# Graph network layers alternating with top-2 mixture-of-experts feed-forward blocks

A Trainium2 kernel in raw Bass, and a series of changes to it. Each change is traced through the code, then its result is given.

The kernel keeps 256 rows of 512 features in `X` and passes them through graph stages (edge counting, diffusion, weighted aggregation, smoothing) and expert stages named `F0`, `F1` and onwards. Each engine runs its own program: the tensor engine writes products into eight PSUM banks of `PS`, the vector and scalar engines move them out, GpSimd computes inverse standard deviations and constants, and the sync engine loads weights. In `F0` the eight experts run one after another: tokens are gathered through one-hot matrices, sent through two matmuls with a Gelu between, and scattered back, while the edge one-hots are accumulated in the `TR` banks. Banks are shared between purposes, so `SMALL` and `HID0` both start at bank 4, and `HID` and `YB` at bank 6. Named semaphores give the order between engines, and `at` shifts a wait by the increments that earlier stages made.

## The inputs

The reference program's inputs, by name, type and shape:

~~~text
x: float32 [256, 512]
src: int32 [4096]
dst: int32 [4096]
edge_weight: float32 [4096]
L0_gnn_W: float32 [512, 512]
L0_gnn_b: float32 [512]
L0_gnn_diffusion_weights: float32 [4]
L0_ffn_gw1: float32 [512, 256]
L0_ffn_gb1: float32 [256]
L0_ffn_gw2: float32 [256, 8]
L0_ffn_gb2: float32 [8]
L0_ffn_we1: float32 [8, 512, 1024]
L0_ffn_be1: float32 [8, 1024]
L0_ffn_we2: float32 [8, 1024, 512]
L0_ffn_be2: float32 [8, 512]
L1_gnn_weight: float32 [512, 512]
L1_gnn_bias: float32 [512]
L1_ffn_Wr: float32 [8, 512]
L1_ffn_W1: float32 [8, 64, 512]
L1_ffn_W2: float32 [8, 512, 64]
L2_gnn_alpha: float32 [1]
L2_gnn_beta: float32 [1]
L2_gnn_sigma: float32 [1]
L2_ffn_Wg: float32 [512, 16]
L2_ffn_bg: float32 [16]
L2_ffn_We: float32 [16, 512, 512]
L2_ffn_be: float32 [16, 512]
L3_gnn_W: float32 [512, 1024]
L3_gnn_b: float32 [512]
L3_ffn_Wr: float32 [512, 8]
L3_ffn_br: float32 [8]
L3_ffn_W1: float32 [8, 512, 64]
L3_ffn_b1: float32 [8, 64]
L3_ffn_W2: float32 [8, 64, 512]
L3_ffn_b2: float32 [8, 512]
~~~

## The kernel

This version passes the check below. Parts that the changes do not touch are left out, as marked.

~~~python
from contextlib import ExitStack
import concourse.bass as bass
from concourse import mybir
ALU = mybir.AluOpType
ACT = mybir.ActivationFunctionType
F32 = mybir.dt.float32
F32R = mybir.dt.float32r
BF16 = mybir.dt.bfloat16
I32 = mybir.dt.int32
U32 = mybir.dt.uint32
AX_X = mybir.AxisListType.X
P = 128
N = 256
NT = N // P
D = 512
DC = D // P
EDGES = 4096
EC = EDGES // P
EU = 4
HU = 8
EXPERTS = 8
H0 = 1024
HC = H0 // P
LN_EPS = 1e-5
NORM_FLOOR = 1e-12
DIFFUSION_STEPS = 3
SMOOTH_STEPS = 10
GATES2 = 16
def build(nc, x, src, dst, edge_weight, L0_gnn_W, L0_gnn_b, L0_gnn_diffusion_weights, L0_ffn_gw1, L0_ffn_gb1,
# ... lines 30 to 33 left out
    with ExitStack() as ctx:
        def sb(name, shape, dt=F32):
            return ctx.enter_context(nc.sbuf_tensor(name, shape, dt))
        sems = {}
        def sig(name):
            if name not in sems:
                sems[name] = ctx.enter_context(nc.semaphore(name))
            return sems[name]
# ... lines 42 to 44 left out
        GIVEN = {
# ... lines 46 to 55 left out
        def at(stage, name, n):
            given = GIVEN[name]
            return sig(name), n + sum(k for s, k in given.items() if every.index(s) < every.index(stage))
        X = sb("X", [P, NT, D])
# ... lines 60 to 176 left out
        PS = ctx.enter_context(nc.psum_tensor("PS", [P, 8, 512], F32))
        TR, OUT, SMALL, HID0, HID = 0, 2, 4, 4, 6
        YB, GB = 6, 7
# ... lines 180 to 182 left out
            def load(to, of, name):
                sp.dma_start(to, of).then_inc(sig(name), 16)
            def load_expert(e, u):
                load(we1_ring[u], L0_ffn_we1[bass.ds(e, 1)].rearrange("a (c p) n -> p (a c) n", p=P), f"ld_we1_slot{u}")
                load(we2_ring[u], L0_ffn_we2[bass.ds(e, 1)].rearrange("a (k p) n -> p (a k) n", p=P), f"ld_we2_slot{u}")
# ... lines 188 to 246 left out
        def _(pool):
            g = nc.gpsimd
            g.iota(iota[:], [[1, N]], base=0, channel_multiplier=0,
                   allow_small_or_imprecise_dtypes=True).then_inc(sig("const_iota"), 1)
            g.memset(ident[:], 0.0).then_inc(sig("pool_fill"), 1)
            g.memset(ones[:], 1.0).then_inc(sig("pool_fill"), 1)
            g.memset(neg_half[:], -0.5).then_inc(sig("pool_fill"), 1)
# ... lines 254 to 256 left out
            def inverse_std(s):
                for t in range(NT):
                    pool.wait_ge(*at(s, "var", t + 1))
                    g.tensor_scalar(rstd[:, t:t + 1], mv[:, t, 1:2], LN_EPS, None, ALU.add).then_inc(sig("var_eps"), 1)
                    pool.wait_ge(sig("var_eps"), NT * every.index(s) + t + 1)
                    g.tensor_tensor(rstd[:, t:t + 1], rstd[:, t:t + 1], neg_half[:, t:t + 1],
                                    ALU.pow).then_inc(sig("rstd"), 1)
# ... lines 264 to 266 left out
            g.memset(ones_b[:], 1.0).then_inc(sig("const_upto"), 1)
            g.memset(before[:], 0.0).then_inc(sig("const_upto"), 1)
            pool.wait_ge(sig("const_upto"), 1)
            g.affine_select(out=upto[:], in_=ones_b[:], compare_op=ALU.is_ge, fill=0.0, base=0,
# ... lines 271 to 292 left out
        def _(dve):
            v = nc.vector
            own = [0]
            def done(ins):
                own[0] += 1
                ins.then_inc(sig("dve_own"), 1)
                dve.wait_ge(sig("dve_own"), own[0])
            def row_stats(t):
                done(v.bn_stats(bn[:, t, :], X[:, t, :]))
                v.bn_aggr(mv[:, t, :], bn[:, t, :]).then_inc(sig("var"), 1)
            def normalise(s, t):
                dve.wait_ge(*at(s, "rstd", t + 1))
                v.tensor_scalar(xn[:, t, :], X[:, t, :], mv[:, t, 0:1], rstd[:, t:t + 1],
                                ALU.subtract, ALU.mult).then_inc(sig("xn"), 1)
            def norm_tile(s, t):
                row_stats(t)
                normalise(s, t)
            def top2(s, t, bias, softmax_of_two):
# ... lines 311 to 341 left out
                v.tensor_tensor(cw[:, t, :], cwa[:, t, :], cwb[:, t, :], ALU.add).then_inc(sig("cw"), 1)
            def take_cwT(s, t):
                dve.wait_ge(*at(s, "cwT_ps", t + 1))
                v.tensor_copy(cwT[:, t * P:(t + 1) * P], PS[0:EXPERTS, SMALL + t, 0:P]).then_inc(sig("cwT"), 1)
            def take_support(s):
                dve.wait_ge(*at(s, "supT_ps", 1))
                v.tensor_copy(supT[:, 0:2, :], PS[:, TR, :]).then_inc(sig("supT0"), 1)
            dve.wait_ge(sig("ld_edges"), 32)
            dve.wait_ge(sig("const_iota"), 1)
# ... lines 351 to 354 left out
            def one_hots(i):
                for u in range(HU):
                    v.tensor_scalar(hot_s8[:, bass.ds(i, 1), u], iota[:], ends8[:, 0, bass.ds(i, 1), u], None,
                                    ALU.is_equal)
                    v.tensor_scalar(hot_d8[:, bass.ds(i, 1), u], iota[:], ends8[:, 1, bass.ds(i, 1), u], None,
                                    ALU.is_equal).then_inc(sig("hot"), 1)
# ... lines 361 to 369 left out
            for t in range(NT):
                dve.wait_ge(sig("G0_h"), t + 1)
                v.tensor_tensor(cur[:, t, :], PS[:, OUT + t, :], b0_b[:], ALU.add).then_inc(sig("G0_cur"), 1)
            dve.wait_ge(sig("counted"), 1)
            for t in range(NT):
# ... lines 375 to 383 left out
            for t in range(NT):
                v.tensor_tensor(adj[:, t, t * P:(t + 1) * P], adj[:, t, t * P:(t + 1) * P], ident[:],
                                ALU.add).then_inc(sig("adj"), 1)
            done(v.tensor_scalar(adj_inv[:], adj_sum[:], 1.0, 1.0, ALU.add, ALU.max))
# ... lines 388 to 390 left out
            for t in range(NT):
                v.tensor_scalar(acc[:, t, :], cur[:, t, :], diff_w[:, 0:1], None, ALU.mult)
                ins = v.tensor_scalar(poly[:, t, :], adj[:, t, :], diff_w[:, 1:2], None, ALU.mult)
            done(ins)
            for k in range(2, DIFFUSION_STEPS + 1):
                for t in range(NT):
                    dve.wait_ge(sig("G0_power"), NT * (k - 2) + t + 1)
                    power = PS[:, (TR, HID)[k % 2] + t, 0:N]
                    if k < DIFFUSION_STEPS:
                        v.tensor_scalar((scaled, scaled2)[(k - 1) % 2][:, t, :], power, adj_inv[:, t:t + 1], None,
                                        ALU.mult).then_inc(sig("G0_scaled"), 1)
                for t in range(NT):
                    ins = v.scalar_tensor_tensor(poly[:, t, :], in0=PS[:, (TR, HID)[k % 2] + t, 0:N],
                                                 scalar=diff_w[:, k:k + 1], in1=poly[:, t, :], op0=ALU.mult, op1=ALU.add)
                    if k == DIFFUSION_STEPS:
                        ins.then_inc(sig("G0_poly"), 1)
                if k < DIFFUSION_STEPS:
                    done(ins)
            for t in range(NT):
                dve.wait_ge(sig("G0_step"), t + 1)
                done(v.scalar_tensor_tensor(acc[:, t, :], in0=PS[:, OUT + t, :], scalar=adj_inv[:, t:t + 1],
                                            in1=acc[:, t, :], op0=ALU.mult, op1=ALU.add))
                done(v.scalar_tensor_tensor(X[:, t, :], in0=acc[:, t, :], scalar=0.0, in1=X[:, t, :],
                                            op0=ALU.max, op1=ALU.add))
                norm_tile("F0", t)
            dve.wait_ge(sig("bias_ps"), 1)
            v.tensor_copy(bias_cols[:], PS[:, 7, 256:326]).then_inc(sig("bias_cols"), 1)
            dve.wait_ge(sig("ld_gate0"), 48)
            dve.wait_ge(sig("const_iota"), 2)
            for t in range(NT):
                top2("F0", t, gb2_b, True)
            dve.wait_ge(sig("F0_place"), 1)
            place = PS[:, GB, 0:NT * EXPERTS].rearrange("p (t e) -> p t e", t=NT)
            done(v.tensor_tensor(slot[:], place, chosen[:], ALU.mult))
            v.tensor_scalar(before[:, 0, 4:4 + EXPERTS], PS[:, GB, 2 * EXPERTS:3 * EXPERTS], float(P), None, ALU.is_gt)
            done(v.tensor_scalar(slot[:], slot[:], -1.0, None, ALU.add))
            def pick_tokens(e):
                for t in range(NT):
                    ins = v.tensor_scalar(pickT[:, t, :], iota[:, 0:P], slot[:, t, bass.ds(e, 1)], None, ALU.is_equal)
                ins.then_inc(sig("F0_pickT"), 1)
            pick_tokens(0)
            for t in range(NT):
                take_cwT("F0", t)
            v.tensor_copy(plan[:, 0, :], before[:, 0, 4:4 + EXPERTS])
            done(v.tensor_tensor(before[:, 1, 4:4 + EXPERTS], before[:, 0, 3:3 + EXPERTS],
                                 before[:, 0, 2:2 + EXPERTS], ALU.add))
            for k in range(1, 3):
                done(v.tensor_tensor(before[:, k + 1, 4:4 + EXPERTS], before[:, k, 4:4 + EXPERTS],
                                     before[:, k, 4 - 2 ** k:4 - 2 ** k + EXPERTS], ALU.add))
            v.tensor_copy(plan[:, 1, :], before[:, 3, 4:4 + EXPERTS]).then_inc(sig("F0_plan"), 1)
            dve.wait_ge(sig("ld_ew"), 16)
            done(v.tensor_copy(ew_hi[:], ew[:]))
            done(v.tensor_tensor(ew_lo[:], ew[:], ew_hi[:].bitcast(F32), ALU.subtract))
            ends = edge_f[:].rearrange("p s (g u) -> p s g u", u=EU)
            hi = ew_hi[:].bitcast(F32).rearrange("p (g u) -> p g u", u=EU)
            lo = ew_lo[:].rearrange("p (g u) -> p g u", u=EU)
            def weighted(g):
                for u in range(EU):
                    v.tensor_scalar(hot_sr[:, u, :], iota[:], ends[:, 0, bass.ds(g, 1), u], None, ALU.is_equal)
                    v.tensor_scalar(hot_dw[:, u, 0:N], iota[:], ends[:, 1, bass.ds(g, 1), u],
                                    hi[:, bass.ds(g, 1), u], ALU.is_equal, ALU.mult)
                    v.tensor_scalar(hot_dw[:, u, N:2 * N], iota[:], ends[:, 1, bass.ds(g, 1), u],
                                    lo[:, bass.ds(g, 1), u], ALU.is_equal, ALU.mult).then_inc(sig("hotw"), 1)
            weighted(0)
            dve.wait_ge(sig("F0_plan"), 1)
            def add_block(e):
                for t in range(NT):
                    ins = v.scalar_tensor_tensor(X[:, t, :], in0=PS[:, OUT + t, :], scalar=cw[:, t, bass.ds(e, 1)],
                                                 in1=X[:, t, :], op0=ALU.mult, op1=ALU.add)
                return ins
            def add_expert(e):
                dve.wait_ge(sig("F0_scattered"), e + 1)
                dve.wait_ge(sig("F0_added"), e + 1)
                add_block(e).then_inc(sig("F0_added"), 1)
            def expert(e, first=False, last=False):
                second = dve.value_load(plan[0:1, 0, bass.ds(e, 1)], min_val=0, max_val=1)
                s = dve.value_load(plan[0:1, 1, bass.ds(e, 1)], min_val=0, max_val=EXPERTS)
                if not last:
                    dve.wait_ge(sig("F0_gath_ps"), e * 2 + 2)
                    pick_tokens(e + 1)
                if not first:
                    add_expert(e - 1)
                else:
                    for t in range(NT):
                        dve.wait_ge(*at("F0", "out", t + 1))
                        ins = v.tensor_tensor(X[:, t, :], PS[:, OUT + t, :], X[:, t, :], ALU.add)
                    ins.then_inc(sig("F0_added"), 1)
                dve.wait_ge(sig("F0_y"), e + 1)
                dve.wait_ge(sig("F0_y_hi"), e + 1)
                v.tensor_tensor(y_lo[:], PS[:, YB, :], y_hi[:].bitcast(F32), ALU.subtract).then_inc(sig("F0_y_lo"), 1)
                with dve.If(second > 0):
                    for t in range(NT):
                        ins = v.tensor_scalar(pickT2[:, t, :], iota[:, P:2 * P], slot[:, t, bass.ds(e, 1)], None,
                                              ALU.is_equal)
# ... lines 485 to 490 left out
                if not last:
                    dve.wait_ge(sig("hotw_used"), e * EU + EU)
                    weighted(e + 1)
            expert(0, first=True)
            with dve.Fori(1, EXPERTS - 1) as i:
                expert(i)
            expert(EXPERTS - 1, last=True)
            dve.wait_ge(sig("hotw_used"), EC)
            for t in range(NT):
                ins = v.tensor_copy(wgt[:, t, :], PS[:, TR + t, 0:N])
            done(ins)
            for t in range(NT):
                v.tensor_tensor(wgt[:, t, :], PS[:, TR + t, N:2 * N], wgt[:, t, :], ALU.add).then_inc(sig("wgt"), 1)
            add_expert(EXPERTS - 1)
            dve.wait_ge(sig("F0_added"), EXPERTS + 1)
# ... lines 506 to 521 left out
            for t in range(NT):
                dve.wait_ge(*at("G1", "out", t + 1))
                done(v.tensor_tensor(X[:, t, :], PS[:, OUT + t, :], X[:, t, :], ALU.add))
                norm_tile("F1", t)
            def small_experts(s, bias):
                top2(s, 0, bias, False)
                take_cwT(s, 0)
                top2(s, 1, bias, False)
                for t in range(NT):
                    if t:
                        take_cwT(s, t)
                    dve.wait_ge(*at(s, "spread", t + 1))
                    dve.wait_ge(*at(s, "act", t + 1))
                    hidden = wide[:, t * DC:(t + 1) * DC, 0:P]
                    v.tensor_tensor(hidden, hidden, PS[:, TR + t, :].rearrange("p (k n) -> p k n", k=DC),
                                    ALU.mult).then_inc(sig("hid"), 1)
            small_experts("F1", None)
            dve.wait_ge(sig("G2_exps"), 2)
            done(v.tensor_scalar(sc[:, 3:4], sc[:, 2:3], 0.25, None, ALU.mult))
            for t in range(NT):
                dve.wait_ge(*at("F1", "out", t + 1))
                done(v.tensor_tensor(X[:, t, :], PS[:, OUT + t, :], X[:, t, :], ALU.add))
                norm_tile("G2", t)
            dve.wait_ge(*at("G2", "xn", NT))
            for t in range(NT):
                v.tensor_tensor_reduce(out=cur[:, t, :], in0=xn[:, t, :], in1=xn[:, t, :], scale=1.0, scalar=0.0,
                                       op0=ALU.mult, op1=ALU.add, accum_out=sm[:, t:t + 1]).then_inc(sig("G2_sumsq"), 1)
            dve.wait_ge(sig("G2_rnorm"), 1)
            for t in range(NT):
                v.tensor_scalar(norm_diag[:, t, :], ident[:], rs[:, t:t + 1], None, ALU.mult).then_inc(sig("G2_norm_diag"), 1)
            dve.wait_ge(sig("G2_cross_ps"), 1)
            dve.wait_ge(sig("const_mask"), 1 + NT)
# ... lines 554 to 556 left out
            for t in range(NT):
                dve.wait_ge(sig("G2_sim"), t + 1)
                v.scalar_tensor_tensor(sim[:, t, :], in0=PS[:, OUT + t, 0:N], scalar=rs[:, t:t + 1], in1=cross[:, t, :],
                                       op0=ALU.mult, op1=ALU.mult).then_inc(sig("G2_masked"), 1)
            for t in range(NT):
# ... lines 562 to 566 left out
            for t in range(NT):
                v.tensor_tensor(loop[:, t, t * P:(t + 1) * P], loop[:, t, t * P:(t + 1) * P], ident[:],
                                ALU.add).then_inc(sig("G2_loop"), 1)
                ins = v.tensor_tensor(loopT[:, t, t * P:(t + 1) * P], loopT[:, t, t * P:(t + 1) * P], ident[:], ALU.add)
                ins.then_inc(sig("G2_loopT"), 1)
            done(v.tensor_scalar(norm[:], norm[:], sc[:, 0:1], sc[:, 0:1], ALU.mult, ALU.add))
# ... lines 573 to 638 left out
            for t in range(NT):
                dve.wait_ge(*at("F3", "out", t + 1))
                v.tensor_tensor(X[:, t, :], PS[:, OUT + t, :], X[:, t, :], ALU.add).then_inc(sig("X_final"), 1)
        @block.scalar
        def _(act):
            a = nc.scalar
            def take_transposed(s, t):
                act.wait_ge(*at(s, "xT", t + 1))
                of = PS[:, TR:TR + 2, :].rearrange("p b (c n) -> p (b c) n", c=2)[:, :, t * P:(t + 1) * P]
                a.activation(xnT[:, :, t * P:(t + 1) * P], of, ACT.Copy).then_inc(sig("xnT"), 1)
            def router_exp(s, t, softmax_of_two=False):
                act.wait_ge(*at(s, "neg_m", t + 1))
                a.activation(ex[:, t, 0:EXPERTS], lg[:, t, 0:EXPERTS], ACT.Exp, bias=neg_m[:, t:t + 1],
                             accum_out=sm[:, t:t + 1]).then_inc(sig("exp"), 1)
                if softmax_of_two:
                    act.wait_ge(sig("F0_gap"), t + 1)
                    a.activation(gap[:, t:t + 1], gap[:, t:t + 1], ACT.Exp).then_inc(sig("F0_gap_exp"), 1)
            def take_support(s):
                act.wait_ge(*at(s, "supT_ps", 2))
                a.activation(supT[:, 2:4, :], PS[:, TR + 1, :], ACT.Copy).then_inc(sig("supT1"), 1)
            def activate(s, t, func, bias):
                act.wait_ge(*at(s, "hidden", t + 1))
                if bias:
                    for k in range(DC):
                        ins = a.activation(wide[:, t * DC + k, 0:P], PS[:, HID + t, k * P:(k + 1) * P], func,
                                           bias=bias_cols[:, 66 + k:67 + k])
                else:
                    ins = a.activation(wide[:, t * DC:(t + 1) * DC, 0:P],
                                       PS[:, HID + t, :].rearrange("p (k n) -> p k n", k=DC), func)
                ins.then_inc(sig("act"), 1)
            for t in range(NT):
                take_transposed("G0", t)
            for c in range(DC):
                act.wait_ge(sig("wT_ps"), c + 1)
                a.activation(w1T[:, c, :], PS[:, 6 + c % 2, :], ACT.Copy).then_inc(sig("w1T"), 1)
            for t in range(NT):
                take_transposed("F0", t)
                if t == 0:
                    act.wait_ge(sig("bias_cols"), 1)
                act.wait_ge(sig("F0_gate"), t + 1)
                for j in range(NT):
                    a.activation(wide[:, j, t * P:(t + 1) * P], PS[:, 6, (t * NT + j) * P:(t * NT + j + 1) * P], ACT.Relu,
                                 bias=bias_cols[:, 64 + j:65 + j]).then_inc(sig("F0_gate_act"), 1)
            for t in range(NT):
                router_exp("F0", t, True)
# ... lines 684 to 686 left out
            def take_gathered(e, u):
                act.wait_ge(sig("F0_gath_ps"), e * 2 + 1)
                a.activation(put[:, u, :], PS[:, YB, 0:N], ACT.Copy).then_inc(sig("F0_gath"), 1)
                act.wait_ge(sig("F0_gath_ps"), e * 2 + 2)
                a.activation(gathT, gb, ACT.Copy).then_inc(sig("F0_gath"), 1)
# ... lines 692 to 695 left out
                def gelu(k, bias, name):
                    a.activation(hid0[:, k, :], PS[:, HID0 + k // 4, (k % 4) * P:(k % 4 + 1) * P], ACT.Gelu,
                                 bias=bias).then_inc(sig(name), 1)
# ... lines 699 to 725 left out
            for c in range(DC):
                act.wait_ge(sig("wT_ps"), DC + c + 1)
                a.activation(w2T[:, c, :], PS[:, 4 + c % 2, :], ACT.Copy).then_inc(sig("w2T"), 1)
            take_support("G1")
# ... lines 730 to 743 left out
            def take_w3T(k):
                act.wait_ge(sig("w3T_ps"), k + 1)
                a.activation(w3T[:, k, :], PS[:, 4 + k % 4, :], ACT.Copy).then_inc(sig("w3T"), 1)
# ... lines 747 to 765 left out
        def _(pe):
            mm = nc.tensor.matmul
            turn = nc.tensor.transpose
            def transposes(s, t):
                pe.wait_ge(*at(s, "xn", t + 1))
                if t:
                    pe.wait_ge(*at(s, "xnT", t))
                for c in range(DC):
                    ins = turn(PS[:, TR + c // 2, (c % 2) * N + t * P:(c % 2) * N + (t + 1) * P],
                               xn[:, t, c * P:(c + 1) * P], ident[:])
                ins.then_inc(sig("xT"), 1)
            def xnT_ready(s, t):
                pe.wait_ge(*at(s, "xnT", t + 1))
            def project(t, lhsT, w, name="out", more=False, first=True):
                for c in range(DC):
                    ins = mm(PS[:, OUT + t, :], lhsT(c, t), w[:, c, :], start=first and c == 0,
                             stop=not more and c == DC - 1)
                if not more:
                    ins.then_inc(sig(name), 1)
            def of_xnT(c, t):
                return xnT[:, c, t * P:(t + 1) * P]
            def of_supT(c, t):
                return supT[:, c, t * P:(t + 1) * P]
            def of_wide(c, t):
                return wide[:, t * DC + c, 0:P]
            def logits(t, lhsT, w, chunks):
                for c in range(chunks):
                    ins = mm(PS[:, SMALL + t, 0:EXPERTS], lhsT(c, t), w[:, c, :], start=c == 0, stop=c == chunks - 1)
                ins.then_inc(sig("logits"), 1)
            def transpose_cw(s, t):
                pe.wait_ge(*at(s, "cw", t + 1))
                turn(PS[0:EXPERTS, SMALL + t, 0:P], cw[:, t, :], ident[:]).then_inc(sig("cwT_ps"), 1)
            def aggregate(m):
                for c in range(DC):
                    for t in range(NT):
                        ins = mm(PS[:, TR + c // 2, (c % 2) * N:(c % 2 + 1) * N], xn[:, t, c * P:(c + 1) * P], m[:, t, :],
                                 start=t == 0, stop=t == NT - 1)
                    if c % 2 == 1:
                        ins.then_inc(sig("supT_ps"), 1)
            def graph_step(lhsT, z, bank, name, ready):
                for t in range(NT):
                    for k in range(NT):
                        if t == 0:
                            ready(k)
                        ins = mm(PS[:, bank + t, :], lhsT[:, k, t * P:(t + 1) * P], z[:, k, :],
                                 start=k == 0, stop=k == NT - 1)
                    ins.then_inc(sig(name), 1)
            pe.wait_ge(sig("const_ident"), 1)
            hot_s8 = hot_s.rearrange("p (g u) n -> p g u n", u=HU)
            hot_d8 = hot_d.rearrange("p (g u) n -> p g u n", u=HU)
            def count_edges(g, first=False, last=False):
                for u in range(HU):
                    pe.wait_ge(sig("hot"), g * HU + (u + 1))
                    for t in range(NT):
                        ins = mm(PS[:, 4 + t, 0:N],
                                 hot_s8[:, bass.ds(g, 1), u, t * P:(t + 1) * P].rearrange("p a n -> p (a n)"),
                                 hot_d8[:, bass.ds(g, 1), u].rearrange("p a n -> p (a n)"),
                                 start=first and u == 0, stop=last and u == HU - 1)
                return ins
            def project_h(t):
                xnT_ready("G0", t)
                pe.wait_ge(sig("ld_w0"), 16)
                project(t, of_xnT, w0, "G0_h")
            count_edges(0, first=True)
            for t in range(NT):
                transposes("G0", t)
            project_h(0)
            with pe.Fori(1, EC // HU - 1) as i:
                count_edges(i)
            project_h(1)
            count_edges(EC // HU - 1, last=True).then_inc(sig("counted"), 1)
            pe.wait_ge(sig("cnt"), NT)
            for t in range(NT):
                for k in range(NT):
                    ins = turn(PS[:, 6 + t, k * P:(k + 1) * P], cnt[:, k, t * P:(t + 1) * P], ident[:])
            ins.then_inc(sig("cntT"), 1)
            pe.wait_ge(sig("adj"), NT)
            for k in range(2, DIFFUSION_STEPS + 1):
                of = (scaled, scaled2)[k % 2]
                for t in range(NT):
                    for j in range(NT):
                        if t == 0:
                            pe.wait_ge(sig("G0_scaled"), NT * (k - 2) + j + 1)
                        ins = mm(PS[:, (TR, HID)[k % 2] + t, 0:N], adj[:, j, t * P:(t + 1) * P], of[:, j, :],
                                 start=j == 0, stop=j == NT - 1)
                    ins.then_inc(sig("G0_power"), 1)
            pe.wait_ge(sig("G0_cur"), NT)
            pe.wait_ge(sig("G0_poly"), NT)
            graph_step(poly, cur, OUT, "G0_step", lambda j: None)
            pe.wait_ge(sig("ld_w1_raw"), 16)
            for c in range(DC):
                if c >= 2:
                    pe.wait_ge(sig("w1T"), c - 1)
                for k in range(DC):
                    ins = turn(PS[:, 6 + c % 2, k * P:(k + 1) * P], w1_raw[:, k, c * P:(c + 1) * P], ident[:])
                ins.then_inc(sig("wT_ps"), 1)
            pe.wait_ge(sig("ld_bias_rows"), 48)
            pe.wait_ge(sig("w1T"), DC)
            turn(PS[:, 7, 256:326], bias_rows[:], ident[0:70, 0:70]).then_inc(sig("bias_ps"), 1)
            pe.wait_ge(sig("ld_gate0"), 48)
            for t in range(NT):
                transposes("F0", t)
                xnT_ready("F0", t)
                for j in range(NT):
                    for c in range(DC):
                        ins = mm(PS[:, 6, (t * NT + j) * P:(t * NT + j + 1) * P], gw1[:, c, j * P:(j + 1) * P],
                                 of_xnT(c, t), start=c == 0, stop=c == DC - 1)
                ins.then_inc(sig("F0_gate"), 1)
                pe.wait_ge(sig("F0_gate_act"), NT * (t + 1))
                logits(t, lambda c, t: wide[:, c, t * P:(t + 1) * P], gw2, NT)
            pe.wait_ge(sig("const_upto"), 3)
            pe.wait_ge(sig("F0_chosen"), 1)
            mm(PS[:, GB, 0:EXPERTS], upto[:], chosen[:, 0, :], start=True, stop=True)
            pe.wait_ge(sig("F0_chosen"), 2)
            for k in range(2):
                cols = PS[:, GB, (k + 1) * EXPERTS:(k + 2) * EXPERTS]
                mm(cols, ones_b[:], chosen[:, 0, :], start=True, stop=False)
                ins = mm(cols, (upto, ones_b)[k][:], chosen[:, 1, :], start=False, stop=True)
            ins.then_inc(sig("F0_place"), 1)
            for t in range(NT):
                transpose_cw("F0", t)
            plans = plan[:].rearrange("p a (g u) -> p a g u", u=2)
            def gather(picks):
                for c in range(DC):
                    for t in range(NT):
                        ins = mm(PS[:, GB, c * P:(c + 1) * P], xn[:, t, c * P:(c + 1) * P], picks[:, t, :],
                                 start=t == 0, stop=t == NT - 1)
                return ins
            def turn_picks(bank, picks):
                for t in range(NT):
                    ins = turn(PS[:, bank, t * P:(t + 1) * P], picks[:, t, :], ident[:])
                return ins
            def gather_expert(e):
                pe.wait_ge(sig("F0_pickT"), e + 1)
                turn_picks(YB, pickT).then_inc(sig("F0_gath_ps"), 1)
                gather(pickT).then_inc(sig("F0_gath_ps"), 1)
            def hidden_units(u, tokens, name):
                for k in range(HC):
                    for c in range(DC):
                        ins = mm(PS[:, HID0 + k // 4, (k % 4) * P:(k % 4 + 1) * P],
                                 we1_ring[u][:, c, k * P:(k + 1) * P], tokens[:, c, :], start=c == 0, stop=c == DC - 1)
                    if k % 4 == 3:
                        ins.then_inc(sig(name), 1)
            def scatter(e, u):
                pe.wait_ge(sig("F0_y_hi"), e + 1)
                pe.wait_ge(sig("F0_y_lo"), e + 1)
                pe.wait_ge(sig("F0_added"), e + 1)
                for t in range(NT):
                    for part, of in enumerate((y_hi, y_lo)):
                        ins = mm(PS[:, OUT + t, :], put[:, u, t * P:(t + 1) * P], of[:], start=part == 0, stop=part == 1)
                ins.then_inc(sig("F0_scattered"), 1)
            def expert(g, u, first=False, last=False):
                e = g * 2 + u
                second = pe.value_load(plans[0:1, 0, bass.ds(g, 1), u], min_val=0, max_val=1)
                s = pe.value_load(plans[0:1, 1, bass.ds(g, 1), u], min_val=0, max_val=EXPERTS)
                pe.wait_ge(sig(f"ld_we1_slot{u}"), g * 16 + 16)
                pe.wait_ge(sig("F0_gath"), e * 2 + 2)
                if first:
                    pe.wait_ge(*at("F0", "cwT", NT))
                hidden_units(u, gathT, "F0_hidden")
                if not first:
                    pe.wait_ge(sig("hotw"), e * EU + 1)
                    scatter(e - 1, (u + 1) % 2)
                else:
                    pe.wait_ge(sig("ld_be2"), 16)
                    for t in range(NT):
                        mm(PS[:, OUT + t, :], cwT[:, t * P:(t + 1) * P], be2_sb[:], start=True,
                           stop=True).then_inc(sig("out"), 1)
                if not last:
                    gather_expert(e + 1)
                    pe.wait_ge(sig("F0_gath"), e * 2 + 3)
                pe.wait_ge(sig(f"ld_we2_slot{u}"), g * 16 + 16)
                for k in range(HC):
                    pe.wait_ge(sig("F0_act"), e * HC + (k + 1))
                    ins = mm(PS[:, YB, :], hid0[:, k, :], we2_ring[u][:, k, :], start=k == 0, stop=k == HC - 1)
                ins.then_inc(sig("F0_y"), 1)
                with pe.If(second > 0):
                    pe.wait_ge(sig("second_dve"), s * 2 + 1)
                    if not last:
                        pe.wait_ge(sig("F0_gath"), e * 2 + 4)
                    turn_picks(HID0, pickT2)
                    gather(pickT2).then_inc(sig("second_pe"), 1)
                    pe.wait_ge(sig("second_act"), s * (HC + 3) + 2)
                    hidden_units(u, gathT2, "second_pe")
                    pe.wait_ge(sig("F0_y_hi"), e + 1)
                    pe.wait_ge(sig("F0_y_lo"), e + 1)
                    for k in range(HC):
                        pe.wait_ge(sig("second_act"), s * (HC + 3) + (k + 3))
                        ins = mm(PS[:, YB, :], hid0[:, k, :], we2_ring[u][:, k, :], start=k == 0, stop=k == HC - 1)
                    ins.then_inc(sig("second_pe"), 1)
                    pe.wait_ge(sig("second_act"), s * (HC + 3) + (HC + 3))
                    pe.wait_ge(sig("F0_added"), e + 1)
                    for t in range(NT):
                        ins = mm(PS[:, OUT + t, :], put2[:, t * P:(t + 1) * P], y2, start=True, stop=True)
                    ins.then_inc(sig("second_pe"), 1)
                for j in range(EU):
                    pe.wait_ge(sig("hotw"), e * EU + (j + 1))
                    for t in range(NT):
                        ins = mm(PS[:, TR + t, :], hot_sr[:, j, t * P:(t + 1) * P], hot_dw[:, j, :],
                                 start=first and j == 0, stop=last and j == EU - 1)
                    ins.then_inc(sig("hotw_used"), 1)
            gather_expert(0)
            pe.wait_ge(sig("F0_plan"), 1)
            expert(0, 0, first=True)
            expert(0, 1)
            with pe.Fori(1, EXPERTS // 2 - 1) as i:
# ... lines 972 to 978 left out
            for c in range(DC):
                turn(PS[:, 6, N + c * EXPERTS:N + (c + 1) * EXPERTS], wr_rows[:, c * P:(c + 1) * P],
                     ident[0:EXPERTS, 0:EXPERTS])
            for t in range(NT):
                ins = mm(PS[:, 6, 0:N], ones[:], cnt[:, t, :], start=t == 0, stop=t == NT - 1)
            ins.then_inc(sig("deg"), 1)
            pe.wait_ge(sig("wgt"), NT)
            scatter(EXPERTS - 1, 1)
            pe.wait_ge(sig("ld_w2_raw"), 16 * DC)
            for c in range(DC):
                if c >= 2:
                    pe.wait_ge(sig("w2T"), c - 1)
                for k in range(DC):
                    ins = turn(PS[:, 4 + c % 2, k * P:(k + 1) * P], w2_raw[:, k, c * P:(c + 1) * P], ident[:])
                ins.then_inc(sig("wT_ps"), 1)
            for t in range(NT):
                for k in range(NT):
                    ins = turn(PS[:, 7, t * N + k * P:t * N + (k + 1) * P], wgt[:, k, t * P:(t + 1) * P], ident[:])
            ins.then_inc(sig("wgtT_ps"), 1)
            pe.wait_ge(*at("G1", "xn", NT))
# ... lines 999 to 1004 left out
            def small_experts(s, wr, w1, w2, b2):
                def hidden(t):
                    for k in range(DC):
                        for c in range(DC):
                            ins = mm(PS[:, HID + t, k * P:(k + 1) * P], w1[:, c, k * P:(k + 1) * P], of_xnT(c, t),
                                     start=c == 0, stop=c == DC - 1)
                    ins.then_inc(sig("hidden"), 1)
                def spread_weights(t):
                    pe.wait_ge(*at(s, "cwT", t + 1))
                    for k in range(DC):
                        ins = mm(PS[:, TR + t, k * P:(k + 1) * P], spread[:, k * P:(k + 1) * P],
                                 cwT[:, t * P:(t + 1) * P], start=True, stop=True)
                    ins.then_inc(sig("spread"), 1)
                for t in range(NT):
# ... lines 1019 to 1027 left out
                for t in range(NT):
                    if b2 is not None:
                        mm(PS[:, OUT + t, :], cwT[:, t * P:(t + 1) * P], b2[:], start=True, stop=False)
                    pe.wait_ge(*at(s, "hid", t + 1))
                    project(t, of_wide, w2, first=b2 is None)
            pe.wait_ge(sig("wr1T"), 1)
            pe.wait_ge(sig("const_spread"), 3)
            small_experts("F1", wr1T, w1T, w2T, None)
            for t in range(NT):
                transposes("G2", t)
            for t in range(NT):
                xnT_ready("G2", t)
            for t in range(NT):
                for c in range(DC):
                    ins = mm(PS[:, OUT + t, 0:N], of_xnT(c, t), xnT[:, c, :], start=c == 0, stop=c == DC - 1)
                ins.then_inc(sig("G2_sim"), 1)
                if t == 0:
# ... lines 1045 to 1048 left out
            def transpose_w3(k):
                for c in range(DC):
                    ins = turn(PS[:, 4 + k % 4, c * P:(c + 1) * P], w3_raw[:, c, k * P:(k + 1) * P], ident[:])
                ins.then_inc(sig("w3T_ps"), 1)
            pe.wait_ge(sig("ld_w3_raw"), 16)
# ... lines 1054 to 1056 left out
            pe.wait_ge(sig("G2_loopT"), NT)
            graph_step(loopT, acc, OUT, "G2_const_ps", lambda k: pe.wait_ge(sig("G2_const"), k + 1))
            pe.wait_ge(sig("G2_loop"), NT)
            pe.wait_ge(sig("G2_loopTs"), NT)
# ... lines 1061 to 1067 left out
            for k in range(SMOOTH_STEPS // 2):
                graph_step(twoT, (other, cur)[k % 2] if k else xn, (OUT, TR)[k % 2], "G2_two",
                           lambda j: pe.wait_ge(sig("G2_cur"), NT * (k - 1) + j + 1) if k else None)
            transposes("F2", 0)
            pe.wait_ge(*at("F2", "xn", NT))
# ... lines 1073 to 1112 left out
_INS = ['x', 'src', 'dst', 'edge_weight', 'L0_gnn_W', 'L0_gnn_b', 'L0_gnn_diffusion_weights', 'L0_ffn_gw1',
# ... lines 1114 to 1117 left out
def kernel(**inputs):
# ... lines 1119 to 1124 left out
    for name in _INS:
        a = _np.ascontiguousarray(inputs[name])
        arrays[f"in_{name}_dram"] = a
        args.append(nc.dram_tensor(f"in_{name}_dram", a.shape, _mybir.dt.from_np(a.dtype), kind="ExternalInput").ap())
    args.append(nc.dram_tensor("out_dram", (N, D), F32, kind="ExternalOutput").ap())
# ... lines 1130 to 1133 left out
~~~

## The check

Each version is built for the chip and then run in the instruction-level simulator with its race detector on. The run must end, and the outputs must be finite and agree with the reference within bounds. A version can fail by a data race (a PSUM bank conflict among them), a semaphore race, a deadlock, NaN or inf, wrong values, a read of memory that it has not written, or a refusal by the build. The simulator fills memory that was never written with NaN and refuses most reads of bytes that still belong to an earlier tile.

## Change 1, to the kernel above

~~~diff
--- before.py
+++ after.py
@@ -429,8 +429,8 @@
                     ins = v.tensor_scalar(pickT[:, t, :], iota[:, 0:P], slot[:, t, bass.ds(e, 1)], None, ALU.is_equal)
                 ins.then_inc(sig("F0_pickT"), 1)
             pick_tokens(0)
-            for t in range(NT):
-                take_cwT("F0", t)
+            done(v.tensor_scalar(before[:, 0, 4:4 + EXPERTS], PS[:, GB, 2 * EXPERTS:3 * EXPERTS], float(P), None,
+                                 ALU.is_gt))
             v.tensor_copy(plan[:, 0, :], before[:, 0, 4:4 + EXPERTS])
             done(v.tensor_tensor(before[:, 1, 4:4 + EXPERTS], before[:, 0, 3:3 + EXPERTS],
                                  before[:, 0, 2:2 + EXPERTS], ALU.add))
~~~

The change replaces the two `take_cwT("F0", t)` calls after `pick_tokens(0)` with a repeat of the `is_gt` comparison that fills row 0 of `before`. Two things are to be checked: whether `PS[:, GB, 2 * EXPERTS:3 * EXPERTS]` still holds the counts, free of other writers, when it is read again, and whether `cwT` is written and signalled as the first `expert` call on the tensor engine requires.

The original `is_gt` reads bank 7 (`GB`), columns 16 to 23, before `pick_tokens(0)`. The repeat stands after the instruction that raises `F0_pickT`. On the tensor engine `gather_expert(0)` waits for `F0_pickT` at 1, runs `turn_picks(YB, pickT)` into bank 6, and goes straight on to `gather(pickT)`, which writes `PS[:, GB, c * P:(c + 1) * P]` on 128 partitions. Chunk 0 covers columns 0 to 127, the counts included. `F0_pickT` covers vector work only through `pick_tokens(0)`, so the repeated read and the gather's write share bank 7 unordered. The Trainium skill's PSUM page makes that a collision.

Both `F0` increments of `cwT` are gone. `expert(0, 0, first=True)` waits on `at("F0", "cwT", NT)` before `hidden_units`. The vector engine's next `take_cwT` is in `F1`, behind its own `expert(0, first=True)`, which waits on `out`; the matmuls that raise `out` stand behind the `cwT` wait. This circle is a second fault, met later because `gather_expert(0)` precedes `expert(0, 0, first=True)`.

Verdict: it fails with a data race.

Result: the version failed with a data race.

~~~text
PsumBankConflict: PSUM bank conflict (core 0): PE WRITE(PS) and the earlier DVE READ(PS) both use PSUM bank 7, partitions 0-31, and nothing orders them: the earlier instruction is DVE instruction #146 and engine PE is only synchronized with DVE instructions through #145. Two engines may not access one 2048-byte PSUM bank within the same 32-partition quadrant at the same time, reads included and whether or not their bytes overlap (here partitions 0-127 on DVE and 0-127 on PE): the bank is one single-ported RAM per partition and the hardware does not arbitrate. On trn2 the NEFF runs to completion and NRT reports TRAINIUM_NC_ERROR_TYPE_PSUM_COLLISION (NRT_EXEC_COMPLETED_WITH_ERR, code 1004), a colliding read can return corrupted data and a colliding Activation or DVE write is mostly dropped; measured for every pairing of a PE write, an Activation read or write and a DVE read or write in one block, clean across quadrants and across banks. Order the two with a semaphore wait, or put them on different banks. (neuron-cc's scheduler fences such pairs, in a pass concourse does not run; Tile serializes the accesses to each PSUM bank.)
[cut]
~~~

## Change 2, to the kernel above

~~~diff
--- before.py
+++ after.py
@@ -920,8 +920,6 @@
                 s = pe.value_load(plans[0:1, 1, bass.ds(g, 1), u], min_val=0, max_val=EXPERTS)
                 pe.wait_ge(sig(f"ld_we1_slot{u}"), g * 16 + 16)
                 pe.wait_ge(sig("F0_gath"), e * 2 + 2)
-                if first:
-                    pe.wait_ge(*at("F0", "cwT", NT))
                 hidden_units(u, gathT, "F0_hidden")
                 if not first:
                     pe.wait_ge(sig("hotw"), e * EU + 1)
~~~

The change removes the tensor engine's wait on `cwT` ahead of `hidden_units` in the first `expert` call. Two things are to be checked: whether some remaining wait orders both `take_cwT("F0", t)` reads of the `SMALL` banks before `hidden_units` writes the `HID0` banks, and whether `cwT` is complete before the matmuls with `be2_sb` read it.

The vector engine issues both `take_cwT("F0", t)` copies, then the copy into `plan[:, 0, :]`, three additions under `done`, and the copy into `plan[:, 1, :]` that raises `F0_plan`. The Trainium skill's PSUM page calls the vector queue a strict FIFO, and its Vector page puts a pipeline flush after every op. When the last copy completes, the two reads of banks 4 and 5 are over. The tensor engine runs `gather_expert(0)`, then `pe.wait_ge(sig("F0_plan"), 1)`, and only then `expert(0, 0, first=True)`, whose `hidden_units` writes banks 4 and 5. That wait orders both reads before both writes.

The matmuls with `be2_sb` read `cwT[:, 0:128]` and `cwT[:, 128:256]`, which the copies for `t` 0 and 1 wrote. They stand after `hidden_units` in the same tensor program, behind the same `F0_plan` wait. Both halves are complete when read. Dropping a wait changes no increment, so later waits on `cwT` see the same totals.

Verdict: it passes the check.

Result: the version passed the check.

## Change 3, on top of change 2

~~~diff
--- before.py
+++ after.py
@@ -429,8 +429,6 @@
                     ins = v.tensor_scalar(pickT[:, t, :], iota[:, 0:P], slot[:, t, bass.ds(e, 1)], None, ALU.is_equal)
                 ins.then_inc(sig("F0_pickT"), 1)
             pick_tokens(0)
-            for t in range(NT):
-                take_cwT("F0", t)
             v.tensor_copy(plan[:, 0, :], before[:, 0, 4:4 + EXPERTS])
             done(v.tensor_tensor(before[:, 1, 4:4 + EXPERTS], before[:, 0, 3:3 + EXPERTS],
                                  before[:, 0, 2:2 + EXPERTS], ALU.add))
@@ -451,6 +449,8 @@
                                     hi[:, bass.ds(g, 1), u], ALU.is_equal, ALU.mult)
                     v.tensor_scalar(hot_dw[:, u, N:2 * N], iota[:], ends[:, 1, bass.ds(g, 1), u],
                                     lo[:, bass.ds(g, 1), u], ALU.is_equal, ALU.mult).then_inc(sig("hotw"), 1)
+            for t in range(NT):
+                take_cwT("F0", t)
             weighted(0)
             dve.wait_ge(sig("F0_plan"), 1)
             def add_block(e):
@@ -927,6 +927,7 @@
                 else:
                     pe.wait_ge(sig("ld_be2"), 16)
                     for t in range(NT):
+                        pe.wait_ge(*at("F0", "cwT", t + 1))
                         mm(PS[:, OUT + t, :], cwT[:, t * P:(t + 1) * P], be2_sb[:], start=True,
                            stop=True).then_inc(sig("out"), 1)
                 if not last:
~~~

The change moves the two `take_cwT("F0", t)` calls from before the `F0_plan` signal to just before `weighted(0)`, and adds a `cwT` wait ahead of each `be2_sb` matmul. Two things are to be checked: whether both copies read the `SMALL` banks before `hidden_units` writes the `HID0` banks, and whether each added wait covers the part of `cwT` that its matmul reads.

The moved copies stand after the copy into `plan[:, 1, :]` that raises `F0_plan`, and after the wait on `ld_ew` and the two `done` instructions for `ew_hi` and `ew_lo`. They read banks `SMALL + t`, 4 and 5, partitions 0 to 7, columns 0 to 127. The tensor engine enters `expert(0, 0, first=True)` after `F0_plan`, waits for the `we1` load and for `F0_gath` at 2, which the scalar engine raises from `F0_gath_ps`, and issues `hidden_units`. Its `k = 0` matmuls write columns 0 to 127 of bank 4 on 128 partitions. Each of those waits can be met with both copies still pending, so the bank 4 read and write are unordered. The Trainium skill's PSUM page makes this a collision, and a matmul that goes first destroys the transposed weights.

Copy `t` writes `cwT[:, t * P:(t + 1) * P]` and raises `cwT` by 1, so each added wait for `t + 1` covers the half its matmul reads. Those waits come after `hidden_units` in the tensor program and cannot protect the banks.

Verdict: it fails with a data race.

Result: the version failed with a data race.

~~~text
PsumBankConflict: PSUM bank conflict (core 0): PE WRITE(PS) and the earlier DVE READ(PS) both use PSUM bank 4, partitions 0-31, and nothing orders them: the earlier instruction is DVE instruction #153 and engine PE is only synchronized with DVE instructions through #150. Two engines may not access one 2048-byte PSUM bank within the same 32-partition quadrant at the same time, reads included and whether or not their bytes overlap (here partitions 0-7 on DVE and 0-127 on PE): the bank is one single-ported RAM per partition and the hardware does not arbitrate. On trn2 the NEFF runs to completion and NRT reports TRAINIUM_NC_ERROR_TYPE_PSUM_COLLISION (NRT_EXEC_COMPLETED_WITH_ERR, code 1004), a colliding read can return corrupted data and a colliding Activation or DVE write is mostly dropped; measured for every pairing of a PE write, an Activation read or write and a DVE read or write in one block, clean across quadrants and across banks. Order the two with a semaphore wait, or put them on different banks. (neuron-cc's scheduler fences such pairs, in a pass concourse does not run; Tile serializes the accesses to each PSUM bank.)
[cut]
~~~
